# A change to a kernel

A Trainium2 kernel in raw Bass. Each change is traced through the code before it is run; then its result is given, and at the end why.

## The inputs

From the reference program:

~~~python
kernel_name = 'mk_cond_seq_d1_seqx_r2_8215a7'
~~~

The reference program's inputs, by name, type and shape:

~~~text
x: float32 [4, 1024, 512]
cond_1024: float32 [4, 512]
L0_cond_g1: float32 [1]
L0_cond_g2: float32 [1]
L0_cond_gq: float32 [1]
L0_cond_gk: float32 [1]
L0_cond_Wqkv: float32 [1536, 512]
L0_cond_bqkv: float32 [1536]
L0_cond_Wproj: float32 [512, 512]
L0_cond_bproj: float32 [512]
L0_cond_Wfc1: float32 [2048, 512]
L0_cond_bfc1: float32 [2048]
L0_cond_Wfc2: float32 [512, 2048]
L0_cond_bfc2: float32 [512]
L0_cond_Wada: float32 [3072, 512]
L0_cond_bada: float32 [3072]
~~~

## The kernel

This version passes the check below. Parts that the changes do not touch are left out, as marked.

~~~python
from contextlib import ExitStack
import concourse.bass as bass
from concourse import mybir
F32 = mybir.dt.float32
F32R = mybir.dt.float32r
ALU = mybir.AluOpType
ACT = mybir.ActivationFunctionType
P = 128
B, T, D = 4, 1024, 512
H, DH = 16, 32
FF = 4 * D
KT = D // P
HG = P // DH
NG = H // HG
CH = 512
NH = T // CH
NT = T // P
CT = CH // P
NC = B * NH
STEPS = NH * NT
BSTEPS = NG * STEPS
ADDS = NT - 1
NM = FF // P
RING = 3
# ... lines 25 to 30 stand in the diff
UNITS = (("k", 0), ("q", 0), ("k", 1), ("q", 1))
NU = len(UNITS)
BUNITS = NG * NU
def products(*steps):
    return {sum(steps[:u]) + i: (u, i, steps[u]) for u in range(NU) for i in range(steps[u])}
SLOW = [products(4, 4, 4, 4)] * (NG - 2) + [products(3, 3, 3, 3)]
SLOW_END = [{st: u for st, (u, i, steps) in t.items() if i == steps - 1} for t in SLOW]
FAST = {3: ("v", 0), 4: ("v", 1), 5: ("v", 2), 6: ("u", 0), 7: ("u", 1), 8: ("v", 3), 9: ("v", 4),
        10: ("u", 2), 11: ("u", 3), 12: ("v", 5), 13: ("v", 6), 14: ("v", 7)}
FAST_END = {s: x[1] for s, x in FAST.items() if x[0] == "u"}
FAST_V = {s: x[1] for s, x in FAST.items() if x[0] == "v"}
def later(table, steps):
    return {s + steps: x for s, x in table.items()}
def of_batch(slow, tight, fast):
    table = {}
    for g in range(NG):
        after = (slow, tight, fast)[max(0, g - NG + 3)]
        for st, u in later(SLOW_END[g] if g < NG - 1 else FAST_END, after).items():
            table[g * STEPS + st] = (0, g + 1, u) if g < NG - 1 else (1, 0, u)
    return {l % BSTEPS: (ahead - l // BSTEPS, g, u) for l, (ahead, g, u) in table.items()}
RAW, SUM, INV, FIN = of_batch(1, 1, 1), of_batch(3, 2, 2), of_batch(4, 3, 3), of_batch(5, 4, 4)
# ... lines 52 to 58 left out
ROWS, COMPACT, INVERT, INVERTED, SPREAD, OUT = 1, 2, 4, 4, 5, 7
SEEN = HG * CH // P
def full(ap):
    return ap.bitcast(F32)
def build_setup(nc, small, dram, wq_hi, wq_lo):
    with ExitStack() as ctx:
        def sb(name, shape, dt=F32):
            return ctx.enter_context(nc.sbuf_tensor(name, shape, dt))
        def sem(name):
            return ctx.enter_context(nc.semaphore(name))
# ... lines 69 to 71 left out
        ada = sb("ada", [B, NA * CH])
        bada = sb("bada_rows", [B, NA * CH])
        cT = sb("cT", [P, KT, B])
        ce = sb("c_exp", [P, KT, B])
        cs = sb("c_sigmoid", [P, KT, B])
        silu = small["silu"][:].rearrange("p (k b) -> p k b", k=KT)
# ... lines 78 to 85 left out
        high, low, gain_chain, zeroed, masks = sem("high"), sem("low"), sem("gain_chain"), sem("zeroed"), sem("masks")
        block = ctx.enter_context(nc.Block())
        @block.sync
        def _(sp):
            sp.dma_start(cT[:], dram["cT"].rearrange("(k p) b -> p k b", p=P)).then_inc(c_in, 16)
            for n, g in enumerate(("g1", "g2", "gq", "gk")):
                sp.dma_start(gains[:, n:n + 1], dram[g].rearrange("(a n) -> a n", a=1).broadcast_to([P, 1])).then_inc(gain_in, 16)
            sp.dma_start(bada[:], dram["bada"][0:NA * CH].rearrange("(a n) -> a n", a=1).broadcast_to([B, NA * CH])).then_inc(bias_in, 16)
            for n in range(NA):
                sp.dma_start(wada[:, :, n * CH:(n + 1) * CH],
                             dram["wadaT"][:, n * CH:(n + 1) * CH].rearrange("(k p) n -> p k n", p=P)).then_inc(wada_in[n], 16)
            sp.wait_ge(ada_out, NA)
            sp.dma_start(dram["ada_b"], ada[:]).then_inc(ada_stored, 16)
            sp.wait_ge(ada_stored, 16)
        @block.gpsimd
        def _(pool):
            ident, bones = small["ident"], small["head_ones"]
            pool.memset(ident[:], 0.0).then_inc(zeroed, 1)
            pool.memset(bones[:], 0.0).then_inc(zeroed, 1)
# ... lines 105 to 116 stand in the diff
            def load(n):
                act.dma_start(wstage[:, :, n * D:(n + 1) * D],
                              dram["wqkvT"][:, n * D:(n + 1) * D].rearrange("(k p) n -> p k n", p=P)).then_inc(wqkv_in[n], 16)
            load(0)
            act.preload_act_table_set("natural_log_exp_and_others")
            act.wait_ge(c_in, 16)
            nc.scalar.activation(ce[:], cT[:], ACT.Exp, scale=-1.0).then_inc(exp_c, 1)
            act.wait_ge(wada_in[0], 16)
            load(1)
            load(2)
            for n in range(3):
                s = slice(n * D, (n + 1) * D)
                act.wait_ge(wqkv_in[n], 16)
                nc.scalar.activation(wq_hi[:, :, s], wstage[:, :, s], ACT.Copy).then_inc(high, 1)
        @block.tensor
        def _(pe):
            pe.wait_ge(silu_c, 1)
            for n in range(NA):
                pe.wait_ge(wada_in[n], 16)
                for k in range(KT):
                    mm = nc.tensor.matmul(pa[n][0:B, :], silu[:, k, :], wada[:, k, n * CH:(n + 1) * CH],
# ... lines 138 to 140 left out
        def _(dve):
            dve.wait_ge(exp_c, 1)
            nc.vector.tensor_scalar(ce[:], ce[:], 1.0, None, ALU.add).then_inc(sig_c, 1)
# ... lines 144 to 146 left out
            nc.vector.tensor_tensor(silu, cT[:], cs[:], ALU.mult).then_inc(silu_c, 1)
            dve.wait_ge(gain_in, 64)
            nc.vector.tensor_scalar(small["x_gain"][:], gains[:, 0:1], float(D) ** 0.5, None, ALU.mult).then_inc(gain_chain, 1)
            nc.vector.tensor_scalar(small["y_gain"][:], gains[:, 1:2], float(D) ** 0.5, None, ALU.mult).then_inc(gain_chain, 1)
            nc.vector.tensor_scalar(small["s_gain"][:], gains[:, 2:3], gains[:, 3:4], float(DH) ** 0.5,
                                    ALU.mult, ALU.mult).then_inc(gain_chain, 1)
            dve.wait_ge(gain_chain, 3)
            nc.vector.tensor_scalar(tmp[:, 0:1], small["s_gain"][:], -1.0, None, ALU.mult).then_inc(gain_chain, 1)
            dve.wait_ge(gain_chain, 4)
            nc.vector.tensor_tensor(tmp[:, 1:2], tmp[:, 0:1], small["s_gain"][:], ALU.max).then_inc(gain_chain, 1)
            dve.wait_ge(gain_chain, 5)
            nc.vector.tensor_scalar(tmp[:, 2:3], tmp[:, 1:2], -1.0, SAFE, ALU.mult, ALU.add).then_inc(gain_chain, 1)
            dve.wait_ge(gain_chain, 6)
            nc.vector.tensor_scalar(small["shift"][:], tmp[:, 2:3], 0.0, None, ALU.min).then_inc(gain_chain, 1)
            for n in range(3):
                s = slice(n * D, (n + 1) * D)
# ... lines 163 to 165 left out
            for n in range(NA):
                dve.wait_ge(ada_mm, n + 1)
                s = slice(n * CH, (n + 1) * CH)
                nc.vector.tensor_tensor(ada[:, s], pa[n][0:B, :], bada[:, s], ALU.add).then_inc(ada_out, 1)
def build_attention(nc, small, dram, wq_hi, wq_lo):
    with ExitStack() as ctx:
        def sb(name, shape, dt=F32):
            return ctx.enter_context(nc.sbuf_tensor(name, shape, dt))
        def sem(name):
            return ctx.enter_context(nc.semaphore(name))
# ... lines 176 to 179 left out
        k_stack = [sb(f"k_stack{s}", [P, HG, T], F32R) for s in range(2)]
        q_stack = [sb(f"q_stack{h}", [P, HG, CH], F32R) for h in range(NH)]
        probs = [sb(f"probs{s}", [P, HG, CH]) for s in range(RING)]
        sums = sb("sums", [P, HG, CH])
        raw = [sb(f"raw{s}", [P, CH]) for s in range(2)]
        squares = sb("squares", [P, CH])
        norms = sb("norms", [P, CH])
# ... lines 187 to 197 left out
        x_sq = sb("x_sq", [P, NT])
        x_sqc = sb("x_sqc", [P, NT])
        x_inv = sb("x_inv", [P, NT])
        scores = [ctx.enter_context(nc.psum_tensor(f"scores{p}", [P, 2, CH], F32)) for p in range(2)]
        pv = [ctx.enter_context(nc.psum_tensor(f"pv{h}", [P, CH], F32)) for h in range(NH)]
        gemm = ctx.enter_context(nc.psum_tensor("gemm", [P, CH], F32))
        aux = ctx.enter_context(nc.psum_tensor("aux", [P, CH], F32))
        ada_w = [t[:] for t in probs] + [sums[:]]
        ada_rows = [slice(i * DH, i * DH + B) for i in range(NA_LATER)]
        silu = small["silu"][:].rearrange("p (k b) -> p k b", k=KT)
        ada_w_in = [sem(f"ada_w_in{i}") for i in range(NA_LATER)]
        ada_bias_in, ada_mm, ada_made, ada_stored = sem("ada_bias_in"), sem("ada_mm_later"), sem("ada_made"), sem("ada_stored_later")
        ADA_LOAD = {3 + 2 * i: i for i in range(NA_LATER)}
        ADA_MM, ADA_MADE, ADA_STORED = 12, 13, 14
        const_in = sem("const_in")
        mod_in, mod_ready = sem("mod_in"), sem("mod_ready")
        x_in = [sem(f"x_in{s}") for s in range(XS)]
        stat, stat_clamped, inv_done, x_normed = sem("stat"), sem("stat_clamped"), sem("inv_done"), sem("x_normed")
# ... lines 216 to 227 stand in the diff
        block = ctx.enter_context(nc.Block())
        def unit_no(b, g, u):
            return b * BUNITS + g * NU + u
        def half_no(b, g, h):
            return b * (NG * NH) + g * NH + h
        def step_no(b, g, st):
            return b * BSTEPS + g * STEPS + st
        def spread_no(b, hh):
            return b * (NG * NH - 1) + hh
# ... lines 237 to 246 stand in the diff
            ahead, group, u = stage.get(g * STEPS + st, (None, None, None)) if st < STEPS else (None, None, None)
            if ahead is None or (ahead == 1 and not more) or (ahead == 0 and alone):
                return None
            return b + ahead, group, u
        def tile_at(table_fast, b, g, st, more):
            at = st - (NG - 1 - g) * STEPS
            return (b + 1, table_fast[at]) if more and at in table_fast else None
        def stages(attend, b_of_loop):
            for st in range(min(FAST_STAT), STEPS + 1):
                attend(-1, NG - 1, st, True, alone=True)
            with b_of_loop(0, B - 1) as b:
                for g in range(NG):
                    for st in range(STEPS):
                        attend(b, g, st, True)
                attend(b, NG - 1, STEPS, True)
            for g in range(NG):
                for st in range(STEPS):
                    attend(B - 1, g, st, False)
            attend(B - 1, NG - 1, STEPS, False)
        @block.sync
        def _(sp):
# ... lines 268 to 270 left out
            def step(b, g, st, more, alone=False):
                fin = unit_at(FIN, b, g, st, more, alone)
                t = tile_at(FAST_STAT, b, g, st, more)
                if (alone and st == min(FAST_STAT)) or (more and g == NG - 2 and st == STEPS - NT):
# ... lines 275 to 285 left out
                hh = None if alone else ended_at(g, st, OUT)
                if hh is not None:
                    store_o(b, hh)
                if fin:
                    fb, fg, u = fin
                    which, half = UNITS[u]
                    n = unit_no(fb, fg, u)
# ... lines 293 to 296 left out
                    src = scratch.rearrange("c (h d) n -> c d h n", h=HG)
                    if which == "k":
                        dst, got = k_stack[fg % 2][:, :, half * CH:(half + 1) * CH], k_in[fg % 2][half]
                        first_step = (fb * NG + fg - 1) * STEPS
                        if alone:
                            first_step = 0
                    else:
                        dst, got = q_stack[half], q_in[half]
                        if not alone:
                            sp.wait_ge(qk_mm, 2 * ((fb * NG + fg - 1) * STEPS + (half + 1) * NT))
                    if which == "k" and not alone:
                        sp.wait_ge(qk_mm, 2 * first_step)
                    for a in range(2):
                        for c in range(2):
                            r = slice((2 * a + c) * DH, (2 * a + c + 1) * DH)
                            part = a if which == "k" else c
                            sp.dma_start(full(dst[r]), src[part]).then_inc(got, 16)
                if not alone and st == STEPS:
                    store_o(b, NG * NH - 1)
                if alone and st == ADA_STORED:
                    sp.wait_ge(ada_made, NA_LATER)
                    for i, r in enumerate(ada_rows):
                        for h in range(NH):
                            sp.dma_start(dram["ada_c"].rearrange("(b h) n -> b h n", h=NH)[:, h, i * CH:(i + 1) * CH], o_out[r, :]).then_inc(ada_stored, 16)
            def store_o(b, hh):
                sp.wait_ge(o_done, b * NG * NH + hh + 1)
                sp.dma_start(dram["heads_out"][b * NH + hh % NH, (hh // NH) * P:(hh // NH + 1) * P, :], o_out[:]).then_inc(o_stored, 16)
            stages(step, sp.Fori)
            sp.wait_ge(o_stored, 16 * B * NG * NH)
            sp.wait_ge(ada_stored, 16 * NA_LATER * NH)
        @block.tensor
        def _(pe):
            def qk(b, g, st, p):
# ... lines 330 to 337 left out
                if st > 0 or g > 0:
                    pe.wait_ge(exp_done, 2 * (n - 1) + p + 1)
                else:
                    pe.wait_ge(exp_done, 2 * BSTEPS * b)
                for i in range(2):
                    h = 2 * p + i
                    mm = nc.tensor.matmul(scores[p][:, i, :], k_stack[s][:, h, j * P:(j + 1) * P], q_stack[half][:, h, :],
                                          start=True, stop=True)
                mm.then_inc(qk_mm, 1)
            def weigh(b, l):
                g, st = l // STEPS, l % STEPS
                half, j = st // NT, st % NT
                n = b * BSTEPS + l
                pe.wait_ge(exp_done, 2 * n + 2)
                if g == 0 and half == 0:
                    pe.wait_ge(v_copied, b * NT + j + 1)
                if j == 0:
                    pe.wait_ge(o_done, b * NG * NH + max(0, g * NH + half - NH + 1))
                for h in range(HG):
                    mm = nc.tensor.matmul(pv[half][h * DH:(h + 1) * DH, :], v_now[:, j, (g * HG + h) * DH:(g * HG + h + 1) * DH],
# ... lines 358 to 365 stand in the diff
                mm.then_inc(rs_mm, 1)
            def aux_wait(waits):
                for s, v in waits:
                    pe.wait_ge(s, v)
            def aux_before(b, g, st, more, alone, kind):
                first = g * STEPS + st + (kind == "turn")
                coming = [(l // BSTEPS + SUM[l % BSTEPS][0], *SUM[l % BSTEPS][1:]) for l in range(first, first + BSTEPS)
                          if l % BSTEPS in SUM]
# ... lines 374 to 380 stand in the diff
                    ended = sum(1 for m in range(NT + ROWS, l + 1, NT) if m < l or kind != "rows")
                    done.append((rows_moved, b * NG * NH + ended))
                return done
            def gemm_free(b, g, st):
                fast = g == NG - 1
                if fast:
                    pe.wait_ge(v_moved, (b + 1) * NT + sum(1 for s in FAST_V if s < st))
                    pe.wait_ge(raw_done, unit_no(b + 1, 0, 0) + sum(1 for s in FAST_END if s < st))
                else:
                    pe.wait_ge(v_moved, (b + 1) * NT)
                    pe.wait_ge(raw_done, unit_no(b, g + 1, SLOW[g][st][0]))
            def unit_products(b, g, u, lo, hi):
                which, half = UNITS[u]
                at = (0 if which == "q" else D) + g * P
                c = slice(half * CH, (half + 1) * CH)
                terms = [(w, h, k) for k in range(KT) for w, h in ((wq_hi, h_hi), (wq_hi, h_lo), (wq_lo, h_hi))]
                for n in range(lo, hi):
                    w, h, k = terms[n]
# ... lines 399 to 401 left out
            def v_products(t, lo, hi):
                c = slice(t * P, (t + 1) * P)
# ... lines 404 to 409 left out
            def fill(b, g, st, more, part, alone):
# ... lines 411 to 430 left out
                if part == 1:
                    un = unit_at(SUM, b, g, st, more, alone)
                    if un:
                        pe.wait_ge(sq_done, unit_no(*un) + 1)
                        aux_wait(aux_before(b, g, st, more, alone, "squares"))
                        nc.tensor.matmul(aux[:], small["head_ones"][:], squares[:], start=True, stop=True).then_inc(ss_mm, 1)
                    t = tile_at(FAST_TURN, b, g, st, more)
                    if t:
                        pe.wait_ge(x_normed, t[0] * NT + t[1] + 1)
                        aux_wait(aux_before(b, g, st, more, alone, "turn"))
                        for k in range(KT):
                            mm = nc.tensor.transpose(aux[:, k * P:(k + 1) * P], xt[t[1] % XS][:, k * P:(k + 1) * P], small["ident"][:])
                        mm.then_inc(turned, 1)
            def step(b, g, st, more, alone=False):
                l = g * STEPS + st
                if alone:
# ... lines 447 to 455 left out
                    if st == STEPS:
                        pe.wait_ge(ada_made, NA_LATER)
                    return
                if st == STEPS:
                    weigh(b, l - 1)
                    row_sums(b, NG * NH - 1, aux_before(b, g, st, more, False, "rows"))
                    return
                qk(b, g, st, 0)
                fill(b, g, st, more, 0, False)
                qk(b, g, st, 1)
                if l > NT and l % NT == ROWS:
                    row_sums(b, l // NT - 1, aux_before(b, g, st, more, False, "rows"))
                fill(b, g, st, more, 1, False)
                if l > 0:
                    weigh(b, l - 1)
            stages(step, pe.Fori)
        @block.scalar
        def _(act):
            act.preload_act_table_set("natural_log_exp_and_others")
            def step(b, g, st, more, alone=False):
                l = g * STEPS + st
                if alone and st in ADA_LOAD:
                    i = ADA_LOAD[st]
                    cols = slice((NA_NOW + i) * CH, (NA_NOW + i + 1) * CH)
                    act.dma_start(ada_w[i], dram["wadaT"][:, cols].rearrange("(k p) n -> p k n", p=P)).then_inc(ada_w_in[i], 16)
                    act.dma_start(inverse[ada_rows[i], :], dram["bada"][cols].rearrange("(a n) -> a n", a=1).broadcast_to([B, CH])).then_inc(ada_bias_in, 16)
                if alone and st == STEPS:
                    act.wait_ge(ada_made, NA_LATER)
                t = tile_at(FAST_SPLIT, b, g, st, more)
                if t:
                    act.wait_ge(h_moved, t[0] * NT + t[1] + 1)
                    nc.scalar.activation(h_hi[:, :, t[1] * P:(t[1] + 1) * P], h_full[:], ACT.Copy).then_inc(hi_done, 1)
                for p in range(2):
                    if not alone and st < STEPS:
# ... lines 490 to 502 stand in the diff
                hh = None if alone else ended_at(g, st, ROWS)
                if hh is not None:
                    n = b * NG * NH + hh
                    act.wait_ge(rs_mm, n + 1)
                    act.wait_ge(o_done, n)
                    nc.scalar.activation(inverse[:], aux[:], ACT.Copy).then_inc(rows_moved, 1)
                    act.wait_ge(rows_moved, n + 1)
                    act.dma_start(dram["rows"], inverse[0:P:DH, :]).then_inc(rows_stored, 16)
                hh = None if alone else ended_at(g, st, COMPACT)
                if hh is not None:
                    act.wait_ge(rows_stored, 16 * (spread_no(b, hh) + 1))
                    act.dma_start(compact[:], dram["rows"].rearrange("h (r n) -> (h r) n", n=SEEN)).then_inc(compact_in, 16)
                hh = None if alone else ended_at(g, st, INVERTED)
                if hh is not None:
                    act.wait_ge(inverted, spread_no(b, hh) + 1)
                    act.dma_start(dram["inverse"].rearrange("h (r n) -> (h r) n", n=SEEN), compact[:]).then_inc(inverse_stored, 16)
                hh = None if alone else ended_at(g, st, SPREAD)
                if hh is not None:
                    act.wait_ge(inverse_stored, 16 * (spread_no(b, hh) + 1))
                    for h in range(HG):
                        act.dma_start(inverse[h * DH:(h + 1) * DH, :], dram["inverse"][h:h + 1, :].broadcast_to([DH, CH])).then_inc(inverse_in, 16)
# ... lines 524 to 587 stand in the diff
                    dve.wait_ge(ada_stored, 16 * NA_LATER * NH)
                if hh < NG * NH - 1:
                    dve.wait_ge(inverse_in, 16 * HG * (spread_no(b, hh) + 1))
                else:
                    dve.wait_ge(rs_mm, n + 1)
                    dve.wait_ge(o_done, n)
                    nc.vector.reciprocal(inverse[:], aux[:]).then_inc(rows_moved, 1)
                    dve.wait_ge(rows_moved, n + 1)
                dve.wait_ge(pv_mm, b * BSTEPS + (hh + 1) * NT)
                dve.wait_ge(o_stored, 16 * n)
                nc.vector.tensor_tensor(o_out[:], pv[hh % NH][:], inverse[:], ALU.mult).then_inc(o_done, 1)
            def invert(b, hh):
                dve.wait_ge(compact_in, 16 * (spread_no(b, hh) + 1))
                nc.vector.reciprocal(compact[:], compact[:]).then_inc(inverted, 1)
            def raw_out(un, alone):
                n = unit_no(*un)
                which, _ = UNITS[un[2]]
                col = (0 if which == "q" else NG) + un[1]
                dve.wait_ge(unit_mm, n + 1)
                if not alone or un[2] >= 2:
                    dve.wait_ge(part_lo, n - 1)
                nc.vector.tensor_scalar(raw[un[2] % 2][:], gemm[:], qk_bias[:, col:col + 1], None, ALU.add).then_inc(raw_done, 1)
            def v_out(b, t):
# ... lines 611 to 614 left out
                nc.vector.tensor_tensor(v_next[:, t, :], gemm[:], v_bias[:], ALU.add).then_inc(v_moved, 1)
            def statistics(b, t):
                n = b * NT + t
                dve.wait_ge(x_in[t % XS], 16 * (b * len(range(t % XS, NT, XS)) + t // XS + 1))
                dve.wait_ge(stat_clamped, n)
                nc.vector.tensor_tensor_reduce(unused[:], xt[t % XS][:], xt[t % XS][:], 1.0, 0.0, ALU.mult, ALU.add,
                                               x_sq[:, t:t + 1]).then_inc(stat, 1)
                dve.wait_ge(stat, n + 1)
                nc.vector.tensor_scalar(x_sqc[:, t:t + 1], x_sq[:, t:t + 1], EPS2, None, ALU.max).then_inc(stat_clamped, 1)
            def normalise(b, t):
                dve.wait_ge(inv_done, b * NT + t + 1)
                nc.vector.tensor_scalar(xt[t % XS][:], xt[t % XS][:], x_inv[:, t:t + 1], small["x_gain"][:],
                                        ALU.mult, ALU.mult).then_inc(x_normed, 1)
            def h_out(b, t):
                n = b * NT + t
                if t == 0:
                    dve.wait_ge(mod_in, 16 * (b + 1))
                    dve.wait_ge(h_moved, n)
                    nc.vector.tensor_scalar(scale1[:], mod[:, KT:2 * KT], 1.0, None, ALU.add).then_inc(mod_ready, 1)
                dve.wait_ge(turned, n + 1)
                dve.wait_ge(mod_ready, b + 1)
                dve.wait_ge(lo_done, n)
                for k in range(KT):
# ... lines 638 to 647 stand in the diff
                nc.vector.scalar_tensor_tensor(r[:], norms[:], 1.0 / EPS2 ** 0.5, r[:], ALU.min, ALU.mult).then_inc(normed, 1)
                dve.wait_ge(normed, n + 1)
                dve.wait_ge(parts_stored, 16 * n)
                gain = small["s_gain"][:] if UNITS[un[2]][0] == "q" else 1.0
                nc.vector.tensor_scalar(parts[:, 0, :], r[:], gain, None, ALU.mult).then_inc(part_hi, 1)
                dve.wait_ge(part_hi, n + 1)
                nc.vector.scalar_tensor_tensor(parts[:, 1, :], r[:], gain, full(parts[:, 0, :]), ALU.mult, ALU.subtract).then_inc(part_lo, 1)
            def step(b, g, st, more, alone=False):
                l = g * STEPS + st
                if not alone and l < NT - AHEAD:
                    take_v(b, l + AHEAD)
                raw_u = unit_at(RAW, b, g, st, more, alone)
                sum_u = unit_at(INV, b, g, st, more, alone)
                fin_u = unit_at(FIN, b, g, st, more, alone)
                fin_first = fin_u and raw_u and (raw_u[2] - fin_u[2]) % 2 == 0
                fin_second = fin_u and sum_u and not fin_first
                if fin_first:
                    make_parts(fin_u)
                if raw_u:
                    raw_out(raw_u, alone)
                t = tile_at(FAST_VOUT, b, g, st, more)
                if t:
                    v_out(*t)
                t = tile_at(FAST_TURN, b, g, st, more)
                if t:
                    normalise(*t)
                if fin_second:
                    make_parts(fin_u)
                if not alone and ended_at(g, st, OUT) is not None:
# ... lines 677 to 684 stand in the diff
                if t:
                    h_out(*t)
                t = tile_at(FAST_STAT, b, g, st, more)
                if t:
                    statistics(*t)
                if fin_u and not fin_first and not fin_second:
                    make_parts(fin_u)
                if alone and st == ADA_MADE:
                    dve.wait_ge(ada_mm, 1)
                    dve.wait_ge(ada_bias_in, 16 * NA_LATER)
                    for r in ada_rows:
                        nc.vector.tensor_tensor(o_out[r, :], scores[0][r, 0, :], inverse[r, :], ALU.add).then_inc(ada_made, 1)
                if st == STEPS and more:
                    dve.wait_ge(pv_mm, (b + 1) * BSTEPS)
                    for j in range(AHEAD):
                        take_v(b + 1, j)
                if not alone and st == STEPS:
                    output(b, NG * NH - 1)
# ... lines 703 to 706 left out
def build_mlp(nc, small, dram):
    with ExitStack() as ctx:
        def sb(name, shape, dt=F32):
            return ctx.enter_context(nc.sbuf_tensor(name, shape, dt))
        def sem(name):
            return ctx.enter_context(nc.semaphore(name))
# ... lines 713 to 718 left out
        heads = [sb(f"heads{s}", [P, KT, P]) for s in range(2)]
# ... lines 720 to 733 left out
        heads_first = [heads[0][:], heads[1][:]] + [a.rearrange("p (k n) -> p k n", k=KT) for a in (act_full[0], act_full[1])]
# ... lines 735 to 757 left out
        pieces = [(wp, slice(None), k) for k in range(KT)]
# ... lines 759 to 765 left out
        before = [max([k for k in range(n) if slot[k] == slot[n]], default=None) for n in range(NW)]
# ... lines 767 to 779 left out
        def turn_bank(c, t, k):
            if isinstance(c, int) and c == 0:
# ... lines 782 to 806 left out
        def _(sp):
            def load_heads(c, t, tile, signal):
                sp.dma_start(tile, dram["heads_out"][c, :, t * P:(t + 1) * P].rearrange("(k p) n -> p k n", p=P)).then_inc(signal, 16)
            def load_x(c, t, tile, signal):
                sp.dma_start(tile, dram["x"].rearrange("b (h n) d -> (b h) n d", h=NH)[c, t * P:(t + 1) * P, :]).then_inc(signal, 16)
# ... lines 812 to 826 left out
            def prepare(c, m):
# ... lines 828 to 832 left out
                if m + 1 in SPLIT:
                    t = SPLIT[m + 1]
                    sp.wait_ge(heads_lo, CT * c + max(0, t - 1))
                    load_heads(c, t, heads[t % 2][:], heads_in[t % 2])
# ... lines 837 to 843 left out
            def finish(c, t):
                sp.wait_ge(out_done, CT * c + t + 1)
                sp.dma_start(dram["out"].rearrange("b (h n) d -> (b h) n d", h=NH)[c, t * P:(t + 1) * P, :],
# ... lines 847 to 851 left out
        def _(act):
# ... lines 853 to 881 left out
            def turn_tile(c, t):
                act.wait_ge(up_mm, NM * c)
                if isinstance(c, int) and c == 0:
# ... lines 885 to 888 left out
                    for k in range(KT // 2, KT):
                        mv = nc.scalar.activation(z_full[t % 2][:, k, :], turn_bank(c, t, k)[:, k * P:(k + 1) * P], ACT.Identity,
                                                  scale=scale1[:, k:k + 1], bias=mod[:, k:k + 1])
# ... lines 892 to 895 left out
            def mlp(c, m):
                n = NM * c + m
                more_weights = late(m) if isinstance(c, int) and c == 0 else ()
# ... lines 899 to 905 left out
                nc.scalar.activation(act_full[m % 2][:], up[m % 2][:], ACT.Gelu_apprx_tanh, bias=f1_bias[:, m:m + 1]).then_inc(gelu_done, 1)
# ... lines 907 to 916 left out
        def _(pool):
            def first():
                gated = y_next[:, CT - 1, :]
                for t in range(CT):
                    r = slice(t * P, (t + 1) * P)
                    pool.wait_ge(heads_hi, t + 1)
                    nc.gpsimd.tensor_tensor(z[1][:, :, r], heads_first[t], full(z[0][:, :, r]), ALU.subtract).then_inc(heads_lo, 1)
                    if t == 0:
                        pool.wait_ge(p_bias_in, 16)
                        pool.wait_ge(gate1_in, 16)
                        nc.gpsimd.tensor_tensor(gated, gate1[:], p_bias[:], ALU.mult).then_inc(proj_bias_gated, 1)
                        pool.wait_ge(proj_bias_gated, 1)
                    pool.wait_ge(x_first_in[t], 16)
                    nc.gpsimd.tensor_tensor(x_first[t], x_first[t], gated, ALU.add).then_inc(x_biased, 1)
# ... lines 931 to 934 left out
            def prepare(c, m):
                if m == NORM:
                    pool.wait_ge(y_clamped, c + 1)
                    nc.gpsimd.tensor_tensor(y_inv[:], y_sqc[:], small["minus_half"][:, 0:CT], ALU.pow).then_inc(y_inverse, 1)
            def turn_tile(c, t):
                r = slice(t * P, (t + 1) * P)
                pool.wait_ge(z_hi, CT * c + t + 1)
                nc.gpsimd.tensor_tensor(z[1][:, :, r], z_full[t % 2][:], full(z[0][:, :, r]), ALU.subtract).then_inc(z_lo, 1)
            def mlp(c, m):
                if m == BIAS:
                    pool.wait_ge(gate2_in, 16 * (c + 1))
                    nc.gpsimd.tensor_tensor(gated_bias[:], gate2[:], f2_bias[:], ALU.mult).then_inc(bias_gated, 1)
                if BIAS < m <= BIAS + CT:
# ... lines 948 to 950 left out
                    nc.gpsimd.tensor_tensor(y[:, t, :], y[:, t, :], gated_bias[:], ALU.add).then_inc(y_biased, 1)
# ... lines 952 to 955 left out
        def _(pe):
# ... lines 957 to 967 left out
            def turn_tile(c, t):
                pe.wait_ge(y_normed, CT * c + t + 1)
                if not (isinstance(c, int) and c == 0):
                    pe.wait_ge(z_moved, CT * c + t)
                for k in range(KT):
                    mm = nc.tensor.transpose(turn_bank(c, t, k)[:, k * P:(k + 1) * P], y_norm[t % 2][:, k * P:(k + 1) * P], small["ident"][:])
                mm.then_inc(turned, 1)
            def down(c, m, tiles):
# ... lines 976 to 978 left out
                for t in tiles:
# ... lines 980 to 986 left out
                    elif t == CT - 1:
# ... lines 988 to 1020 left out
            for t in range(CT):
                r = slice(t * P, (t + 1) * P)
# ... lines 1023 to 1037 left out
        def _(dve):
# ... lines 1039 to 1042 left out
            def make_y(c, t):
# ... lines 1044 to 1047 left out
                nc.vector.tensor_tensor(yt, proj[:], p_bias[:], ALU.add).then_inc(proj_moved, 1)
# ... lines 1049 to 1051 left out
                nc.vector.tensor_tensor(yt, yt, gate1[:], ALU.mult).then_inc(y_gated, 1)
                dve.wait_ge(y_gated, n + 1 - CT)
                dve.wait_ge(x_in, 16 * (n + 1 - CT))
                nc.vector.tensor_tensor(yt, yt, x_tile[:], ALU.add).then_inc(y_done, 1)
                square(c, t)
            def square(c, t):
# ... lines 1058 to 1062 left out
                nc.vector.tensor_tensor_reduce(y_norm[t % 2][:], yt, yt, 1.0, 0.0, ALU.mult, ALU.add, y_sq[:, t:t + 1]).then_inc(y_stat, 1)
            def prepare(c, m):
                if m in SPLIT:
# ... lines 1066 to 1069 left out
                    nc.vector.tensor_copy(heads_parts[:, 0, :, :], heads[t % 2][:]).then_inc(heads_hi, 1)
                    dve.wait_ge(heads_hi, n + 1)
                    nc.vector.tensor_tensor(heads_parts[:, 1, :, :], heads[t % 2][:], full(heads_parts[:, 0, :, :]), ALU.subtract).then_inc(heads_lo, 1)
# ... lines 1073 to 1076 left out
            def clamp(c):
# ... lines 1078 to 1080 left out
                nc.vector.tensor_scalar(y_sqc[:], y_sq[:], EPS2, None, ALU.max).then_inc(y_clamped, 1)
                dve.wait_ge(mod_in, 16 * (c + 1))
                nc.vector.tensor_scalar(scale1[:], mod[:, KT:2 * KT], 1.0, None, ALU.add).then_inc(mod_ready, 1)
            def normalise(c, t):
                nc.vector.tensor_scalar(y_norm[t % 2][:], y_next[:, t, :], y_inv[:, t:t + 1], small["y_gain"][:],
                                        ALU.mult, ALU.mult).then_inc(y_normed, 1)
            def turn_tile(c, t):
# ... lines 1088 to 1097 left out
                for k in range(KT // 2 if isinstance(c, int) and c == 0 else KT):
                    mv = nc.vector.tensor_scalar(z_full[t % 2][:, k, :], turn_bank(c, t, k)[:, k * P:(k + 1) * P], scale1[:, k:k + 1], mod[:, k:k + 1],
                                                 ALU.mult, ALU.add)
# ... lines 1101 to 1104 left out
            def mlp(c, m):
                if isinstance(c, int) and c == 0:
                    for n in late(m):
                        split_low(n)
            def first():
# ... lines 1110 to 1112 left out
                for t in range(CT):
                    dve.wait_ge(x_biased, t + 1)
                    dve.wait_ge(proj_mm, t + 1)
                    nc.vector.tensor_tensor(y_next[:, t, :], acc[t][:], gate1[:], ALU.mult).then_inc(proj_moved, 1)
                    dve.wait_ge(proj_moved, t + 1)
                    nc.vector.tensor_tensor(y_next[:, t, :], y_next[:, t, :], x_first[t], ALU.add).then_inc(y_done, 1)
# ... lines 1119 to 1128 left out
            def finish(c, t):
# ... lines 1130 to 1132 left out
                dve.wait_ge(out_stored[t % 2], 16 * (CT // 2 * c + t // 2))
                if t == 0:
                    dve.wait_ge(gate2_in, 16 * (c + 1))
                    dve.wait_ge(y_biased, CT * (c + 1))
                nc.vector.tensor_tensor(r[:], acc[t][:], gate2[:], ALU.mult).then_inc(acc_moved, 1)
                dve.wait_ge(acc_moved, n + 1)
                nc.vector.tensor_tensor(r[:], r[:], y[:, t, :], ALU.add).then_inc(out_done, 1)
                if t == CT - 1 and not (isinstance(c, int) and c == NC - 1):
                    take_over(c)
            chunks(first, prepare, turn_tile, mlp, finish, dve.Fori)
def program(nc, x, cT, wadaT, bada, wqkvT, bqkv, bqkT, wprojT, bproj, wfc1T, bfc1T, wfc2T, bfc2, g1, g2, gq, gk, out):
    dram = dict(x=x, cT=cT, wadaT=wadaT, bada=bada, wqkvT=wqkvT, bqkv=bqkv, bqkT=bqkT, wprojT=wprojT, bproj=bproj,
                wfc1T=wfc1T, bfc1T=bfc1T, wfc2T=wfc2T, bfc2=bfc2, g1=g1, g2=g2, gq=gq, gk=gk, out=out)
    dram["ada_b"] = nc.dram_tensor("ada_b", [B, NA_NOW * CH], F32, kind="Internal").ap()
    dram["ada_c"] = nc.dram_tensor("ada_c", [NC, NA_LATER * CH], F32, kind="Internal").ap()
    dram["parts"] = nc.dram_tensor("parts_scratch", [NU, 2, P, CH], F32, kind="Internal").ap()
    dram["rows"] = nc.dram_tensor("rows_scratch", [HG, CH], F32, kind="Internal").ap()
    dram["inverse"] = nc.dram_tensor("inverse_scratch", [HG, CH], F32, kind="Internal").ap()
# ... lines 1151 to 1157 stand in the diff
            wq_hi = weights.enter_context(nc.sbuf_tensor("wqkv_hi", [P, KT, 3 * D], F32R))
            wq_lo = weights.enter_context(nc.sbuf_tensor("wqkv_lo", [P, KT, 3 * D], F32R))
            build_setup(nc, small, dram, wq_hi, wq_lo)
            build_attention(nc, small, dram, wq_hi, wq_lo)
        build_mlp(nc, small, dram)
def kernel(x, cond_1024, L0_cond_g1, L0_cond_g2, L0_cond_gq, L0_cond_gk, L0_cond_Wqkv, L0_cond_bqkv, L0_cond_Wproj,
           L0_cond_bproj, L0_cond_Wfc1, L0_cond_bfc1, L0_cond_Wfc2, L0_cond_bfc2, L0_cond_Wada, L0_cond_bada):
    import numpy as np
    import concourse.bacc as bacc
    from concourse.bass_utils import run_bass_kernel_spmd
    def turned(a):
        return np.ascontiguousarray(np.asarray(a).T)
    bqkv = np.ascontiguousarray(L0_cond_bqkv)
    arrays = {
        "x": np.ascontiguousarray(x), "cT": turned(cond_1024), "wadaT": turned(L0_cond_Wada),
        "bada": np.ascontiguousarray(L0_cond_bada), "wqkvT": turned(L0_cond_Wqkv), "bqkv": bqkv,
        "bqkT": turned(bqkv[:2 * D].reshape(2 * NG, P)), "wprojT": turned(L0_cond_Wproj),
        "bproj": np.ascontiguousarray(L0_cond_bproj), "wfc1T": turned(L0_cond_Wfc1),
# ... lines 1176 to 1181 left out
    args.append(nc.dram_tensor("out", (B, T, D), F32, kind="ExternalOutput").ap())
# ... lines 1183 to 1185 left out
~~~

## The check

Each version is built for the chip and then run in the instruction-level simulator with its race detector on. The run must end, and the outputs must be finite and agree with the reference within bounds. A version can fail by a data race, a semaphore race, a deadlock, NaN or inf, wrong values, a read of memory that it has not written, or a refusal by the build. The simulator fills memory that was never written with NaN and refuses most reads of bytes that still belong to an earlier tile.

## Change 1, to the kernel above

~~~diff
--- before.py
+++ after.py
@@ -25,6 +25,7 @@
 EPS2 = 1e-24
 LN_SCALE = 2.0 ** 16
 LN_BIAS = 8 * 0.6931471805599453
+LN_FLOOR = 1e-9 * EPS2 * LN_SCALE
 NA_NOW = 2 * D // CH
 NA_LATER = 6 * D // CH - NA_NOW
 SAFE = 64.0
@@ -105,12 +106,13 @@
             pool.memset(small["ones"][:], 1.0).then_inc(masks, 1)
             pool.memset(small["minus_half"][:], -0.5).then_inc(masks, 1)
             pool.memset(small["ln_bias"][:], LN_BIAS).then_inc(masks, 1)
+            pool.memset(small["ln_floor"][:], LN_FLOOR).then_inc(masks, 1)
             pool.wait_ge(zeroed, 2)
             pool.affine_select(out=ident[:], in_=ident[:], compare_op=ALU.not_equal, fill=1.0, base=0,
                                pattern=[[-1, P]], channel_multiplier=1).then_inc(masks, 1)
             for h in range(HG):
                 r = slice(h * DH, (h + 1) * DH)
-                pool.wait_ge(masks, 4 + h)
+                pool.wait_ge(masks, 5 + h)
                 pool.memset(bones[r, r], 1.0).then_inc(masks, 1)
         @block.scalar
         def _(act):
@@ -216,12 +218,12 @@
         turned, h_moved, hi_done, lo_done = sem("turned"), sem("h_moved"), sem("hi_done"), sem("lo_done")
         v_mm, v_moved, v_copied = sem("v_mm"), sem("v_moved"), sem("v_copied")
         unit_mm, raw_done, sq_done = sem("unit_mm"), sem("raw_done"), sem("sq_done")
-        ss_mm, ss_moved, ln_done, norm_done = sem("ss_mm"), sem("ss_moved"), sem("ln_done"), sem("norm_done")
+        ss_mm, ln_done, norm_done = sem("ss_mm"), sem("ln_done"), sem("norm_done")
         normed, part_hi, part_lo, parts_stored = sem("normed"), sem("part_hi"), sem("part_lo"), sem("parts_stored")
         k_in = [[sem(f"k_in{s}_{h}") for h in range(NH)] for s in range(2)]
         q_in = [sem(f"q_in{h}") for h in range(NH)]
         qk_mm, exp_done, pv_mm = sem("qk_mm"), sem("exp_done"), sem("pv_mm")
-        add_v, add_p = sem("add_v"), sem("add_p")
+        added = sem("added")
         rs_mm, rows_moved, o_done, o_stored = sem("rs_mm"), sem("rows_moved"), sem("o_done"), sem("o_stored")
         rows_stored, compact_in, inverted = sem("rows_stored"), sem("compact_in"), sem("inverted")
         inverse_stored, inverse_in = sem("inverse_stored"), sem("inverse_in")
@@ -237,10 +239,6 @@
         def ended_at(g, st, steps):
             l = g * STEPS + st - steps
             return l // NT - 1 if l >= NT and l % NT == 0 and (st < STEPS or steps >= NT) else None
-        def heads_of(engine, b, l):
-            last = isinstance(b, int) and b == B - 1 and l // STEPS == NG - 1
-            split = 3 if last else 2
-            return slice(0, split) if engine == "vector" else slice(split, HG)
         def adds_before(l):
             return ADDS * (l // NT) + max(1, l % NT)
         def unit_at(stage, b, g, st, more, alone):
@@ -358,8 +356,7 @@
                                           probs[l % RING][:, h, :], start=(j == 0), stop=(j == NT - 1))
                 mm.then_inc(pv_mm, 1)
             def row_sums(b, hh, waits):
-                pe.wait_ge(add_v, (b * NG * NH + hh + 1) * ADDS)
-                pe.wait_ge(add_p, (b * NG * NH + hh + 1) * ADDS)
+                pe.wait_ge(added, (b * NG * NH + hh + 1) * ADDS)
                 aux_wait(waits)
                 for h in range(HG):
                     mm = nc.tensor.matmul(aux[h * DH:(h + 1) * DH, :], small["ones"][:], sums[:, h, :], start=True, stop=True)
@@ -374,7 +371,7 @@
                 ahead, group, u = [x for x in coming if not (alone and x[0] == 0)][0]
                 if not more and ahead > 0:
                     group, u = 0, 0
-                done = [(ss_moved, unit_no(b + ahead, group, u))]
+                done = [(ln_done, unit_no(b + ahead, group, u))]
                 done.append((h_moved, (b + 1) * NT + (sum(1 for s in FAST_TURN if s < st) if more and g == NG - 1 else 0)))
                 if not alone:
                     l = g * STEPS + st
@@ -490,13 +487,10 @@
                         if l >= RING:
                             if p == 0:
                                 act.wait_ge(pv_mm, b * BSTEPS + l - RING + 1)
-                                act.wait_ge(add_v, b * NG * NH * ADDS + adds_before(l - RING))
-                            else:
-                                act.wait_ge(add_p, b * NG * NH * ADDS + adds_before(l - RING))
-                        elif l == 0:
+                                act.wait_ge(added, b * NG * NH * ADDS + adds_before(l - RING))
+                        elif l == 0 and p == 0:
                             act.wait_ge(pv_mm, b * BSTEPS)
-                            act.wait_ge(add_v, b * NG * NH * ADDS)
-                            act.wait_ge(add_p, b * NG * NH * ADDS)
+                            act.wait_ge(added, b * NG * NH * ADDS)
                         act.wait_ge(qk_mm, 2 * step_no(b, g, st) + p + 1)
                         nc.scalar.activation(probs[l % RING][:, 2 * p:2 * p + 2, :], scores[p][:], ACT.Exp,
                                              bias=small["shift"][:]).then_inc(exp_done, 1)
@@ -524,64 +518,47 @@
                 un = unit_at(INV, b, g, st, more, alone)
                 if un:
                     n = unit_no(*un)
-                    act.wait_ge(ss_moved, n + 1)
-                    nc.scalar.activation(norms[:], norms[:], ACT.Ln, scale=LN_SCALE).then_inc(ln_done, 1)
+                    act.wait_ge(ss_mm, n + 1)
+                    act.wait_ge(normed, n)
+                    nc.scalar.activation(norms[:], aux[:], ACT.Ln, scale=LN_SCALE, bias=small["ln_floor"][:]).then_inc(ln_done, 1)
                     act.wait_ge(ln_done, n + 1)
                     nc.scalar.activation(norms[:], norms[:], ACT.Exp, scale=-0.5, bias=small["ln_bias"][:]).then_inc(norm_done, 1)
+                un = unit_at(RAW, b, g, st, more, alone)
+                if un:
+                    n = unit_no(*un)
+                    act.wait_ge(raw_done, n + 1)
+                    act.wait_ge(ss_mm, n)
+                    nc.scalar.activation(squares[:], raw[un[2] % 2][:], ACT.Square).then_inc(sq_done, 1)
             stages(step, act.Fori)
         @block.gpsimd
         def _(pool):
-            def add(b, l):
-                j = l % NT
-                heads = heads_of("gpsimd", b, l)
-                hh = b * NG * NH + l // NT
-                if j == 0:
-                    return
-                pool.wait_ge(exp_done, 2 * (b * BSTEPS + l) + 2)
-                if j == 1:
-                    pool.wait_ge(rs_mm, hh)
-                    a = probs[(l - 1) % RING][:, heads, :]
-                else:
-                    pool.wait_ge(add_p, hh * ADDS + j - 1)
-                    a = sums[:, heads, :]
-                nc.gpsimd.tensor_tensor(sums[:, heads, :], a, probs[l % RING][:, heads, :], ALU.add).then_inc(add_p, 1)
             def step(b, g, st, more, alone=False):
-                l = g * STEPS + st
                 t = tile_at(FAST_SPLIT, b, g, st, more)
                 if t:
                     c = slice(t[1] * P, (t[1] + 1) * P)
                     pool.wait_ge(hi_done, t[0] * NT + t[1] + 1)
                     nc.gpsimd.tensor_tensor(h_lo[:, :, c], h_full[:], full(h_hi[:, :, c]), ALU.subtract).then_inc(lo_done, 1)
-                if not alone and l > 0:
-                    add(b, l - 1)
                 t = tile_at(FAST_STAT, b, g, st, more)
                 if t:
                     n, k = t[0] * NT + t[1], t[1]
                     pool.wait_ge(stat_clamped, n + 1)
                     nc.gpsimd.tensor_tensor(x_inv[:, k:k + 1], x_sqc[:, k:k + 1], small["minus_half"][:, 0:1], ALU.pow).then_inc(inv_done, 1)
-                un = unit_at(RAW, b, g, st, more, alone)
-                if un:
-                    n, r = unit_no(*un), raw[un[2] % 2]
-                    pool.wait_ge(raw_done, n + 1)
-                    pool.wait_ge(ss_mm, n)
-                    nc.gpsimd.tensor_tensor(squares[:], r[:], r[:], ALU.mult).then_inc(sq_done, 1)
             stages(step, pool.Fori)
         @block.vector
         def _(dve):
             def add(b, l):
                 j = l % NT
-                heads = heads_of("vector", b, l)
                 hh = b * NG * NH + l // NT
                 if j == 0:
                     return
-                dve.wait_ge(exp_done, 2 * (b * BSTEPS + l) + (heads.stop + 1) // 2)
+                dve.wait_ge(exp_done, 2 * (b * BSTEPS + l) + 2)
                 if j == 1:
                     dve.wait_ge(rs_mm, hh)
-                    a = probs[(l - 1) % RING][:, heads, :]
+                    a = probs[(l - 1) % RING]
                 else:
-                    dve.wait_ge(add_v, hh * ADDS + j - 1)
-                    a = sums[:, heads, :]
-                nc.vector.tensor_tensor(sums[:, heads, :], a, probs[l % RING][:, heads, :], ALU.add).then_inc(add_v, 1)
+                    dve.wait_ge(added, hh * ADDS + j - 1)
+                    a = sums
+                nc.vector.tensor_tensor(sums[:], a[:], probs[l % RING][:], ALU.add).then_inc(added, 1)
             def output(b, hh):
                 n = b * NG * NH + hh
                 if hh == 0:
@@ -638,10 +615,6 @@
                     mv = nc.vector.tensor_scalar(h_full[:, k, :], aux[:, k * P:(k + 1) * P], scale1[:, k:k + 1],
                                                  mod[:, k:k + 1], ALU.mult, ALU.add)
                 mv.then_inc(h_moved, 1)
-            def sums_out(un):
-                dve.wait_ge(ss_mm, unit_no(*un) + 1)
-                dve.wait_ge(normed, unit_no(*un))
-                nc.vector.tensor_scalar(norms[:], aux[:], EPS2, None, ALU.max).then_inc(ss_moved, 1)
             def make_parts(un):
                 n, r = unit_no(*un), raw[un[2] % 2]
                 dve.wait_ge(norm_done, n + 1)
@@ -677,8 +650,6 @@
                     output(b, ended_at(g, st, OUT))
                 if not alone and ended_at(g, st, INVERT) is not None:
                     invert(b, ended_at(g, st, INVERT))
-                if sum_u:
-                    sums_out(sum_u)
                 if not alone and l > 0:
                     add(b, l - 1)
                 t = tile_at(FAST_HOUT, b, g, st, more)
@@ -1151,7 +1122,7 @@
     dram["heads_out"] = nc.dram_tensor("heads_out", [NC, D, CH], F32, kind="Internal").ap()
     with ExitStack() as ctx:
         small = {}
-        for name, cols in (("ident", P), ("head_ones", P), ("ones", DH), ("minus_half", CT), ("ln_bias", 1), ("shift", 1),
+        for name, cols in (("ident", P), ("head_ones", P), ("ones", DH), ("minus_half", CT), ("ln_bias", 1), ("ln_floor", 1), ("shift", 1),
                            ("silu", KT * B), ("x_gain", 1), ("y_gain", 1), ("s_gain", 1)):
             small[name] = ctx.enter_context(nc.sbuf_tensor(name, [P, cols], F32))
         with ExitStack() as weights:
~~~

### Trace

1. The diff in order.
 - `LN_FLOOR` is a new constant.
 - In setup, pool adds `memset(small["ln_floor"])` with `masks` +1, and the wait becomes `masks >= 5 + h`.
 - `ss_moved` is removed. `add_v` and `add_p` become `added`.
 - `heads_of` is removed.
 - `row_sums` waits on `added`.
 - `aux_before` returns `ln_done` in place of `ss_moved`.
 - The ACT waits before the probs Exp use `added`, at p == 0 only.
 - ACT at INV reads PSUM `aux` directly with a Ln into `norms`. ACT at RAW computes `squares`.
 - Pool loses the adds and the squares.
 - DVE adds all four heads and loses `sums_out`.
 - `small` gains `ln_floor` [P, 1].

2. Masks. Memsets of `ones`, `minus_half`, `ln_bias` and `ln_floor` give 4, and `affine_select` makes 5. The h = 0 wait is 5, and h = 3 waits for 8 after three bones memsets. The counts agree. `ln_floor` is written in setup under that name, before attention reads it.

3. Values. LN_FLOOR = 1e-9 * 1e-24 * 65536, about 6.6e-29, a normal fp32. For a zero sum, Ln gives about -65, and Exp(32.5 + 5.5) is about 3e16. `make_parts` still takes `ALU.min` with 1e12. For ordinary sums the floor vanishes. This is finite and sound. ACT may read PSUM fp32, so the operand is legal.

4. Does `added` guard the `probs` ring? At l = 3, ACT waits for `adds_before(0)` = 1, the add with j = 1, which reads slots 0 and 1. At l = 11, `adds_before(8)` = 7 + 1 = 8, the j = 1 add of the second half. At l = 0 the wait is b * 56, which covers slots 1 and 2 too. The p = 1 Exp follows the p = 0 wait on the same queue. The DVE add waits for `exp_done` 2 * l + 2, both halves of the heads. `sums` is protected by `rs_mm >= hh` at j = 1 and by `added` later. Closed.

5. `squares`, `raw` and `norms`. ACT Square waits for `raw_done >= n + 1` and `ss_mm >= n`, so PE has finished with the previous squares. `raw` is rewritten two units later behind `part_lo >= n - 1`, and that chain passes through `norm_done`, `ss_mm` and `sq_done`. Ln waits for `normed >= n`, so DVE has read the previous `norms`; the in-place Exp waits for `ln_done`. `aux` is rewritten only after `ln_done`. No unordered access is found here.

6. Where do the stages now fall? NT = 8, STEPS = 16, NG = 4, BSTEPS = 64.
 - Groups 0 and 1 have SLOW_END 3, 7, 11, 15. SUM is at 6, 10, 14 and 2 of the next group; INV is one step later at 7, 11, 15, 3.
 - Group 2 has SLOW_END 2, 5, 8, 11, SUM 4, 7, 10, 13, INV 5, 8, 11, 14.
 - Group 3 has FAST_END 6, 7, 10, 11, SUM 8, 9, 12, 13, INV 9, 10, 13, 14.

 Row sums run where l % 8 == 1 and l > 8, thus at steps 1 and 9 of a group (not at step 1 of group 0), and once more at `st == STEPS`, after group 3.

7. Question: can `row_sums` wait for a Ln that ACT has queued behind the same row sums? The steps that matter have INV at 1 or 9. Groups 0, 1 and 2 have none. Group 3 has INV of u0 at step 9, l = 57, and 57 % 8 == 1.

8. PE at b = 0, l = 57. `qk(9, 0)`, fill and `qk(9, 1)` are issued, then `row_sums(b, l // NT - 1)` with hh = 6. In `aux_before(..., "rows")`, `first` = 57. `SUM[57]` is (1, 0, 1), since 48 + 7 + 2 = 57. So the first of `coming` is (1, 0, 1), and the wait is `ln_done >= unit_no(b + 1, 0, 1)` = 16 + 1 = 17. Units 0 to 15 give 16; the 17th increment is the Ln of unit 16, which is u0 of batch 1.

9. ACT at l = 57. Both Exps run, since their qk products were issued. Next comes `ended_at(3, 9, ROWS)`: l - 1 = 56, 56 % 8 == 0, so hh = 6. ACT then meets `act.wait_ge(rs_mm, n + 1)` with n = 6, thus 7. Only below that, after the SPREAD block, stands `un = unit_at(INV, ...)`; `INV[57]` = (1, 0, 0) gives unit 16, whose Ln would bring `ln_done` to 17.

10. Is there another source for either value? `ln_done` is incremented only by that Ln, and `rs_mm` 7 only by the `row_sums` that PE is about to issue. `row_sums` waits for `aux_before` before its matmuls. PE waits for `ln_done` 17, and ACT waits for `rs_mm` 7 ahead of the instruction that makes 17. The cycle has two members and no timing in it. Before the change, the value came from DVE's `sums_out` at its own step 9, on a queue that did not wait for these row sums at that point.

11. Does execution reach l = 57? The prologue with `alone` has no rows block, so ACT does Ln u0 at its step 9 freely and PE's SUM of u1 follows. In batch 0, the row sums at l = 9, 17, 25, 33, 41 and 49 meet only units whose Ln stood at an earlier ACT step. For l = 49, group 2's last INV is at step 14, l = 46. Nothing printed stops these earlier. The call with `more=True` applies to b = 0, so `coming` is not replaced by (0, 0).

12. The turn transposes use the same `ln_done` and could meet a similar cycle if `FAST_TURN` shared step 8. That table is left out, and the finding does not need it.

13. Weighing. Data accesses appear ordered, values appear sound and the space growth is one column. The cycle at b = 0, group 3, step 9 is certain on every schedule. The forecast is a hang: PE at `ln_done >= 17`, ACT at `rs_mm >= 7`.

Verdict before the run: it deadlocks (chance of passing: 3 in 100).

### Result

The version deadlocked.

~~~text
DeadlockException: Deadlock detected!
simulate(): machine quiescent with 6 timeline(s) still parked — deadlock:
  Core 0: PE waits for ACT, ACT waits for PE.
  The program has branches, so an instruction said to be still to come may never run.
  Core 0: PE is stuck at I-2705 (EventSemaphore, just before kernel.py:362): ln_done (Sem148) is 16 and must be >= 17. ACT I-4181 (Activation, kernel.py:523) adds 1 on each pass of its loop, and ACT is stuck in that loop at I-5255; 27 more instructions would add to it.
  Core 0: ACT is stuck at I-5255 (EventSemaphore, just before kernel.py:502): rs_mm (Sem164) is 6 and must be >= 7. PE I-1292 (Matmult, kernel.py:362) adds 1 on each pass of its loop, and PE is stuck in that loop at I-2705; 15 more instructions would add to it.
  Core 0: SP is stuck at I-538 (DMACopy, kernel.py:293): part_lo (Sem152) is 16 and must be >= 17. DVE I-6392 (TensorScalarPtr, kernel.py:627) adds 1 on each pass of its loop, and DVE is stuck in that loop at I-7306; 27 more instructions would add to it.
  Core 0: DVE is stuck at I-7306 (EventSemaphore, just before kernel.py:592): v_mm (Sem141) is 12 and must be >= 13. PE I-2438 (Matmult, kernel.py:404) adds 1 on each pass of its loop, and PE is stuck in that loop at I-2705; 7 more instructions would add to it.
  Core 0: PL is stuck at I-6018 (TensorTensor, kernel.py:545): stat_clamped (Sem134) is 16 and must be >= 17. DVE I-7016 (TensorScalarPtr, kernel.py:600) adds 1 on each pass of its loop, and DVE is stuck in that loop at I-7306; 7 more instructions would add to it.
~~~

## Trying a fix

Steps 8 and 9 found this cycle: PE's `ln_done` 16 against 17 and ACT's `rs_mm` 6 against 7. SP, DVE and Pool are parked downstream. A repair must place ACT's INV block ahead of its ROWS block; dropping PE's wait would leave `aux` unguarded.

~~~diff
--- before.py
+++ after.py
@@ -495,4 +495,12 @@
                         nc.scalar.activation(probs[l % RING][:, 2 * p:2 * p + 2, :], scores[p][:], ACT.Exp,
                                              bias=small["shift"][:]).then_inc(exp_done, 1)
+                un = unit_at(INV, b, g, st, more, alone)
+                if un:
+                    n = unit_no(*un)
+                    act.wait_ge(ss_mm, n + 1)
+                    act.wait_ge(normed, n)
+                    nc.scalar.activation(norms[:], aux[:], ACT.Ln, scale=LN_SCALE, bias=small["ln_floor"][:]).then_inc(ln_done, 1)
+                    act.wait_ge(ln_done, n + 1)
+                    nc.scalar.activation(norms[:], norms[:], ACT.Exp, scale=-0.5, bias=small["ln_bias"][:]).then_inc(norm_done, 1)
                 hh = None if alone else ended_at(g, st, ROWS)
                 if hh is not None:
@@ -516,12 +524,4 @@
                     for h in range(HG):
                         act.dma_start(inverse[h * DH:(h + 1) * DH, :], dram["inverse"][h:h + 1, :].broadcast_to([DH, CH])).then_inc(inverse_in, 16)
-                un = unit_at(INV, b, g, st, more, alone)
-                if un:
-                    n = unit_no(*un)
-                    act.wait_ge(ss_mm, n + 1)
-                    act.wait_ge(normed, n)
-                    nc.scalar.activation(norms[:], aux[:], ACT.Ln, scale=LN_SCALE, bias=small["ln_floor"][:]).then_inc(ln_done, 1)
-                    act.wait_ge(ln_done, n + 1)
-                    nc.scalar.activation(norms[:], norms[:], ACT.Exp, scale=-0.5, bias=small["ln_bias"][:]).then_inc(norm_done, 1)
                 un = unit_at(RAW, b, g, st, more, alone)
                 if un:
~~~

At l = 57 the Ln of unit 16 needs `ss_mm` 17, issued by PE at step 8, and `normed` 16, made earlier. It brings `ln_done` to 17 before ACT asks for `rs_mm` 7. At steps 10 and 13 the Ln now precedes COMPACT and SPREAD, yet its `normed` comes from DVE work that needs neither. No count or space changes. The main risk is a later fault that the hang hid, such as a race or a wait in left-out lines. Chance of passing: 87 in 100.

The patched version passed the check.

The run confirms the cycle and the cure in the simulator; the patched version was not run on a chip. "A repair must place ACT's INV block ahead of its ROWS block" is too strong: PE's wait needs the Ln alone, and the in-place Exp could stay below. The patch keeps the whole change, but at `l` = 57 the `ROWS` copy now queues behind both activations. The try leaves out `l` = 37, where the Ln also moves above SPREAD; its `normed` 12 comes from DVE's step at `l` = 36, which does not need that SPREAD. The printed code shows no second place to mend.

## Why change 1 failed

Two in-order streams with crossed waits can never finish. The rule comes from the code; the Trainium skill's PSUM page calls the ScalarE queue strict FIFO, and its page on debugging hangs lists unsatisfiable semaphore waits as a cause. Before the change, DVE's `sums_out` freed `aux`, on a queue without this wait for the row sums at that point. A chip would hang too (not run).

The trace in hindsight. The forecast was right, and steps 8, 9 and 10 decided it. Step 11 rightly places the first stop at `l` = 57: recounted, the row sums at 9, 17, 25, 33, 41 and 49 need `ln_done` 5, 7, 9, 11, 14 and 16, each made by a Ln at an earlier ACT step.

Step 12 rests on the left-out `FAST_TURN` table, and the result settles its condition. A turn at step 8 would have made PE wait for the Ln of unit 16 already at `l` = 56, and the message has PE stopped at the row sums. The patched version does not change the table.

The hang came too early to test steps 3 to 5, on values and data order, in full. The patched version keeps those waits and operands, moves the Ln and its Exp together, and passes.

To carry over. When the read that frees a shared buffer moves to another engine, check at every step where that engine also waits for the next writer of the buffer, or for work queued behind that writer, whether the freeing instruction stands above that wait, including steps where two stage tables coincide.
